# A change to a kernel

A Trainium2 kernel in raw Bass. Each change is traced through the code before it is run; then its result is given, and at the end why.

## The inputs

From the reference program:

~~~python
kernel_name = 'mk_adaln_attn_ffn_d1_seqx_r8_0d362e'
~~~

The reference program's inputs, by name, type and shape:

~~~text
x: float32 [32, 128, 128]
cond_64: float32 [32, 64]
fside_16xSxS_0: float32 [16, 128, 128]
mask_BxS_bk0: bool [32, 128]
L0_cond_wt: float32 [8, 128]
L0_cond_wg: float32 [8, 64]
L0_cond_w_gate: float32 [8, 128, 64]
L0_cond_w_up: float32 [8, 128, 64]
L0_cond_w_down: float32 [8, 64, 128]
L0_cond_sw_gate: float32 [128, 128]
L0_cond_sw_up: float32 [128, 128]
L0_cond_sw_down: float32 [128, 128]
L0_attn_ln_g: float32 [128]
L0_attn_ln_b: float32 [128]
L0_attn_in_proj_w: float32 [512, 128]
L0_attn_conv_w: float32 [256, 1, 4]
L0_attn_conv_b: float32 [256]
L0_attn_x_proj_w: float32 [40, 256]
L0_attn_dt_proj_w: float32 [256, 8]
L0_attn_dt_proj_b: float32 [256]
L0_attn_A_log: float32 [256, 16]
L0_attn_D: float32 [256]
L0_attn_out_proj_w: float32 [128, 256]
L0_cond2_g_in: float32 [128]
L0_cond2_null_attn_bias: float32 [16]
L0_cond2_Wq: float32 [128, 1024]
L0_cond2_Wkv: float32 [128, 128]
L0_cond2_Wo: float32 [1024, 128]
L0_cond2_g_out: float32 [128]
L0_ffn_router_W: float32 [128, 15]
L0_ffn_router_b: float32 [15]
L0_ffn_sW1: float32 [128, 128]
L0_ffn_sb1: float32 [128]
L0_ffn_sW2: float32 [128, 128]
L0_ffn_sb2: float32 [128]
L0_ffn_eW1: float32 [15, 128, 128]
L0_ffn_eb1: float32 [15, 128]
L0_ffn_eW2: float32 [15, 128, 128]
L0_ffn_eb2: float32 [15, 128]
~~~

## The kernel

This version passes the check below. Parts that the changes do not touch are left out, as marked.

~~~python
from contextlib import ExitStack
import concourse.bass as bass
from concourse import mybir
ALU = mybir.AluOpType
ACT = mybir.ActivationFunctionType
AX = mybir.AxisListType
F32 = mybir.dt.float32
BF16 = mybir.dt.bfloat16
U8 = mybir.dt.uint8
P = 128
GB = 4
T = GB * P
EPS = 1e-5
NEG = -1.0e30
TAPS = 4
NS = 16
NH, DH = 16, 64
EA, KA = 8, 2
ED, KD = 15, 3
DTR = 8
LEAK = 0.01
CLAMP = 30.0
WORK = 5
SENT = -1.0
def head_at(pos):
    quad, j = divmod(pos, 4)
    return 8 * (quad // 2) + 2 * j + quad % 2
class Steps:
    def __init__(self, sem, names):
        self.sem, self.names, self.no, self.next = sem, names, {n: i for i, n in enumerate(names)}, 0
        assert len(self.no) == len(names)
    def done(self, name):
        assert self.names[self.next] == name, (self.names[self.next], name)
        self.next = (self.next + 1) % len(self.names)
        return self.sem, 1
    def at(self, name, g=0):
        return self.sem, g * len(self.names) + self.no[name] + 1
class WorkBanks:
    def __init__(self, uses, before=()):
        n = len(uses)
        assert len(set(uses)) == n and n >= WORK
        self.last = uses[-WORK:]
        self.bank = {u: (i - n) % WORK for i, u in enumerate(uses)}
        self.prev = {}
        holder = {i: (u, True) for i, u in enumerate(before)}
        for u in uses:
            self.prev[u] = holder.get(self.bank[u])
            holder[self.bank[u]] = (u, False)
SHIFT = {"mix": 3, "pre": 2, "scan": 2, "att": 1, "ffn": 0}
# ... lines 50 to 75 left out
      for item in [("scan", f"h{s}"), *a, ("scan", f"d{s}"), *b, ("scan", f"r{s}"), *c]],
# ... lines 77 to 113 left out
DVE_STEPS = {
    "mix": {"lgA": ["lg"], "router": router_steps(KA), **{f"m{k}": [f"lk{k}", f"gu{k}", f"h{k}"] for k in range(4)}, "m4": ["lk4", "h4"],
            "norm": NORM_V},
    "pre": {"bc": ["bc_r", "bc_lo"], "d": ["cl0", "cl1"], "sp": ["de0", "de1", "du"]},
    "scan": {"start": ["drive0"], **{f"h{s}": [f"state{s}"] for s in range(NS)},
             **{f"d{s}": [f"drive{s + 1}"] for s in range(NS - 1)}, **{f"r{s}": [f"read{s}"] for s in range(NS)}},
# ... lines 120 to 122 left out
    "ffn": {"norm": NORM_V, "lgD": ["lg"], "router": router_steps(KD), **{f"e{e}": [f"c{e}"] for e in range(ED)}, "fin": ["out"]},
}
POOL_STEPS = {
    "pre": {"xy": ["xy"]},
# ... lines 127 to 133 stand in the diff
    return [step for st, item in SCHEDULE if st == stage for step in table[stage].get(item, [])]
def body_uses(stages):
    return [(st, u) for st, item in SCHEDULE if st in stages and st != "scan"
            for u in PE_STEPS[st].get(item, []) if not u.startswith("acc")]
def mixture_block_kernel(nc, A, out):
    x, cond_64, fside, mask = A["x"], A["cond_64"], A["fside_16xSxS_0"], A["mask_BxS_bk0"]
    NB = x.shape[0]
    NG = NB // GB
    assert x.shape[1] == P and x.shape[2] == P and NB % GB == 0
    with ExitStack() as ctx:
        def sb(name, shape, dt=F32):
            return ctx.enter_context(nc.sbuf_tensor(name, shape, dt))
        def sem(name):
            return ctx.enter_context(nc.semaphore(name))
        work = [ctx.enter_context(nc.psum_tensor(f"work{i}", [P, 512], F32)) for i in range(WORK)]
# ... lines 149 to 151 left out
        ident = sb("ident", [P, P])
        ident_bf = sb("ident_bf", [P, P], BF16)
        ones_row = sb("ones_row", [1, P])
        ones_bf = sb("ones_bf", [P, P], BF16)
        eps_col = sb("eps_col", [P, 1])
        sel_bc = sb("sel_bc", [96, 32], BF16)
        sel_a = sb("sel_a", [3 * EA, EA, 64], BF16)
        sel_d = sb("sel_d", [P, ED], BF16)
        w_gate = sb("w_gate", [P, EA, 64])
        w_up = sb("w_up", [P, EA, 64])
        w_down = sb("w_down", [P, 4, P])
        sw_gate = sb("sw_gate", [P, P])
        sw_up = sb("sw_up", [P, P])
        sw_down = sb("sw_down", [P, P])
        wt_n = sb("wt_n", [EA, P])
        wg_n = sb("wg_n", [EA, 64])
        cond_n = sb("cond_n", [NB, 64])
        wt_t = sb("wt_t", [P, EA])
        wg_t = sb("wg_t", [64, EA])
        cond_t = sb("cond_t", [64, NB])
        cond_logits = sb("cond_logits", [P, NB, EA])
        conv_w = sb("conv_w", [P, 2, TAPS])
        conv_t = sb("conv_t", [P, TAPS, 2, P])
        res_t = sb("res_t", [P, 2, P])
        out_t = sb("out_t", [P, 2, P])
        xp_t = sb("xp_t", [P, 2, 104])
        dtw_t = sb("dtw_t", [104, 2, P])
        a_neg = sb("a_neg", [P, 2, NS])
        cols = sb("cols", [P, 12])
        conv_b, dt_b, d_skip = cols[:, 0:2], cols[:, 2:4], cols[:, 4:6]
        ln_g, ln_b, g_in, g_out, sb1, sb2 = (cols[:, i:i + 1] for i in range(6, 12))
        w_q = sb("w_q", [P, NH * DH])
        w_k2 = sb("w_k2", [P, 2, DH])
        w_vn = sb("w_vn", [P, DH + NH])
        null_sum = sb("null_sum", [P, NH])
        null_v = sb("null_v", [P, 1])
        vn_row = sb("vn_row", [1, DH + NH])
        w_o = sb("w_o", [P, 8, P])
        o_row = sb("o_row", [1, P])
        bias = sb("bias", [P, NH, P])
        mask_u8 = sb("mask_u8", [P, T], U8)
        r_w = sb("r_w", [P, ED])
        r_b = sb("r_b", [1, ED])
        f_w1 = sb("f_w1", [P, ED, P])
        f_w2 = sb("f_w2", [P, ED, P])
        fs_w1 = sb("fs_w1", [P, P])
        fs_w2 = sb("fs_w2", [P, P])
        f_b1 = sb("f_b1", [P, ED])
        eb2_p = sb("eb2_p", [3 * ED, 3, P], BF16)
        x_n = sb("x_n", [P, GB, P])
        x_t = sb("x_t", [P, T])
        stats = {st: sb(f"stats_{st}", [P, GB, 6]) for st in ("mix", "att", "ffn")}
        mv = {st: sb(f"mv_{st}", [P, GB, 2]) for st in ("mix", "att", "ffn")}
        rstd = {st: sb(f"rstd_{st}", [P, GB]) for st in ("mix", "att", "ffn")}
        xn_n = {st: sb(f"xn_n_{st}", [P, GB, P]) for st in ("mix", "att", "ffn")}
# ... lines 207 to 212 left out
        pr = {"mix": sb("pr_mix", [P, GB, 16]), "ffn": sb("pr_ffn", [P, GB, 24])}
# ... lines 214 to 217 left out
        cw3 = {st: sb(f"cw3_{st}", [P, GB, P], BF16) for st in both}
        cw3_t = {"mix": sb("cw3_t_mix", [3 * EA, T], BF16), "ffn": sb("cw3_t_ffn", [3 * ED, T], BF16)}
# ... lines 220 to 223 left out
        xn_t = sb("xn_t", [P, GB, TAPS - 1 + P])
# ... lines 225 to 231 left out
        decay = sb("decay", [P, 2, 2 * T])
        chain = sb("chain", [P, 3, 2 * T])
# ... lines 234 to 239 left out
        v_a = sb("v_a", [P, GB, DH + 1])
        s_null = sb("s_null", [P, GB, NH])
        key_mask = sb("key_mask", [P, T], BF16)
        sc = sb("sc", [P, 2, NH, P])
# ... lines 244 to 246 left out
        den = sb("den", [P, NH])
        o_n = sb("o_n", [P, NH, DH])
        o_t = sb("o_t", [P, 8, P])
        a_n = sb("a_n", [P, GB, P])
        xf_t = sb("xf_t", [P, T])
        fh = sb("fh", [P, 4, T])
        ff_t = fh[:, 0, :]
# ... lines 254 to 276 stand in the diff
        pe_mix, pe_pre, pe_scan, pe_att, pe_ffn = (pe_s[st] for st in STAGES)
        act_mix, act_pre, act_scan, act_att, act_ffn = (act_s[st] for st in STAGES)
# ... lines 279 to 286 stand in the diff
            **{f"wide{k}": (dve_mix, f"h{k}") for k in range(4)},
            "moe": (act_mix, "y"), "xnT": (act_mix, "xnT"),
            **{u: (act_pre, u) for u in ("u0", "u1", "r0", "r1")},
# ... lines 290 to 293 left out
            **{f"{w}_{b}": (act_att, f"{w}_{b}") for b in range(GB) for w in ("t0", "t1", "t2", "t3", "o0", "o1", "wo")},
            **{f"pv{i}_{b}": (dve_att, f"on{i}_{b}") for b in range(GB) for i in range(3)},
            "xfT": (act_ffn, "xfT"), "lgD": (dve_ffn, "lg"), "cwD": (act_ffn, "cw3"), "z15": (act_ffn, "h15"),
# ... lines 297 to 316 stand in the diff
            for i in range(LOOP[1], NG):
                body(i, banks_of[i], stages_of(i))
        block = ctx.enter_context(nc.Block())
        def row(ap):
            return ap.rearrange("(a n) -> a n", a=1)
        ip = A["L0_attn_in_proj_w"]
# ... lines 323 to 382 stand in the diff
                    if not first(g):
                        sp.wait_ge(*dve_att.at("mask", g - 1))
                    sp.dma_start(mask_u8[:], mask[bass.ds(g * GB, GB), :].rearrange("(o b) s -> o (b s)", o=1)
                                 .to_broadcast([P, T])).then_inc(mask_loaded, 16)
                if "mix" in stages:
                    g = i + SHIFT["mix"]
                    if not first(g):
                        sp.wait_ge(*pool_pre.at("xy", g - 1))
                    sp.dma_start(x_n[:], x[bass.ds(g * GB, GB), :, :].rearrange("b s d -> s b d")
                                 ).then_inc(x_loaded, 16)
                if "ffn" in stages:
                    g = i + SHIFT["ffn"]
# ... lines 395 to 413 stand in the diff
                for stage, item in SCHEDULE:
                    if stage not in stages or item not in POOL_STEPS.get(stage, {}):
                        continue
                    g = i + SHIFT[stage]
                    if item == "xy":
# ... lines 419 to 422 left out
                        pool.tensor_tensor(xy[:], x_n[:], y_n[:], ALU.add).then_inc(*pool_pre.done("xy"))
                    elif stage == "scan":
                        s = int(item[1:])
                        if s == 1:
# ... lines 427 to 429 left out
                            pool.tensor_tensor(y_sum[:], chain[:, 0, :], chain[:, 1, :],
                                               ALU.add).then_inc(*pool_scan.done("y1"))
                        else:
                            pool.wait_ge(*pool_scan.at(f"y{s - 1}", g))
                            pool.wait_ge(*dve_scan.at(f"read{s}", g))
                            pool.tensor_tensor(y_sum[:], y_sum[:], chain[:, s % 3, :],
                                               ALU.add).then_inc(*pool_scan.done(f"y{s}"))
                    else:
                        b = int(item[1:])
                        s = b % 2
                        pool.wait_ge(*dve_att.at(f"mn_{b}", g))
                        pool.tensor_tensor(p_null[:, s, :], s_null[:, b, :], smax[:, s, :],
# ... lines 442 to 478 stand in the diff
                act.activation(rstd[stage][:], mv[stage][:, :, 1], ACT.Ln, bias=eps_col[:]).then_inc(*mine.done("lnv"))
                act.wait_ge(*mine.at("lnv", g))
                act.activation(rstd[stage][:], rstd[stage][:], ACT.Exp, scale=-0.5).then_inc(*mine.done("rstd"))
            def weights_t(stage, use, n, src, g):
                act.wait_ge(*pe_s[stage].at(use, g))
                act.activation(cw3_t[stage][:], src[:].bitcast(BF16)[0:n, 0:T], copy).then_inc(*act_s[stage].done("cw3"))
            def mix(item, g, out_of):
                if item == "xT":
                    act.wait_ge(*pe_mix.at("xT", g))
                    act.activation(x_t[:], out_of("xT")[:], copy).then_inc(*act_mix.done("xT"))
                elif item == "router":
                    act.wait_ge(*dve_mix.at("ls", g))
                    act.activation(pr["mix"][:, :, 0:EA], lg["mix"][:, :, 0:EA], ACT.Exp,
                                   scale=0.5).then_inc(*act_mix.done("exp"))
# ... lines 493 to 513 left out
            def pre(item, g, out_of):
                if item in ("su0", "su1"):
# ... lines 516 to 519 left out
                    act.activation(u_c[:, h, :], out_of(f"u{h}")[:], ACT.Silu,
                                   bias=conv_b[:, h:h + 1]).then_inc(*act_pre.done(f"u{h}"))
# ... lines 522 to 554 left out
            def att(item, g, out_of):
# ... lines 556 to 560 left out
                elif item[0] == "q":
                    k = int(item[1:])
                    act.wait_ge(*pe_att.at(f"q{k}", g))
                    act.activation(q_t[:, k, :], out_of(f"q{k}")[:], copy,
                                   scale=DH ** -0.5).then_inc(*act_att.done(f"q{k}"))
# ... lines 566 to 595 left out
            def ffn(item, g, out_of):
# ... lines 597 to 611 left out
                elif item == "z15":
                    act.wait_ge(*pe_ffn.at("z15", g))
                    act.activation(fh[:, 3, :], out_of("z15")[:], ACT.Relu, bias=sb1).then_inc(*act_ffn.done("h15"))
                elif item in FFN_EXPERTS:
# ... lines 616 to 621 left out
                    act.activation(fh[:, e % 3, :], out_of(f"z{e}")[:], ACT.Relu,
                                   bias=f_b1[:, e:e + 1]).then_inc(*act_ffn.done(f"h{e}"))
                elif item == "fin":
                    act.wait_ge(*pe_ffn.at("acc14", g))
                    act.activation(ff_t, ffn_sum[:], ACT.Identity, bias=sb2).then_inc(*act_ffn.done("ff"))
            todo = {"mix": mix, "pre": pre, "scan": scan, "att": att, "ffn": ffn}
            def body(i, banks, stages):
# ... lines 629 to 669 stand in the diff
                    dve.bn_stats(stats[stage][:, b, :], src[:, b, :]).then_inc(*mine.done(f"st{b}"))
                dve.wait_ge(*mine.at(f"st{GB - 1}", g))
                dve.memset(gap[:, gaps:gaps + 1], 0.0)
                for b in range(GB):
                    dve.bn_aggr(mv[stage][:, b, :], stats[stage][:, b, :]).then_inc(*mine.done(f"mv{b}"))
                dve.wait_ge(*others.at("rstd", g))
                for b in range(GB):
                    dve.tensor_scalar(xn_n[stage][:, b, :], src[:, b, :], mv[stage][:, b, 0:1], rstd[stage][:, b:b + 1],
                                      ALU.subtract, ALU.mult).then_inc(*mine.done(f"xn{b}"))
            def router(stage, g, E, K, gaps):
# ... lines 680 to 684 left out
                dve.tensor_reduce(mx_[:], lg_[:, :, 0:E], AX.X, ALU.max).then_inc(*mine.done("mx"))
# ... lines 686 to 699 left out
                dve.tensor_tensor(cw_[:, :, 0:E], pr_[:, :, 0:E], rest_[:, :, 0:E], ALU.subtract).then_inc(*mine.done("sel"))
# ... lines 701 to 724 left out
                    dve.tensor_tensor(lg["mix"][:, :, 0:EA], out_of("lgA")[:, 0:GB * EA].rearrange("p (b e) -> p b e", b=GB),
                                      cond_logits[:, bass.ds(g * GB, GB), :], ALU.add).then_inc(*dve_mix.done("lg"))
# ... lines 727 to 854 left out
            def ffn(item, g, out_of):
# ... lines 856 to 860 left out
                    dve.tensor_copy(lg["ffn"][:, :, 0:ED],
                                    out_of("lgD")[:, 0:GB * ED].rearrange("p (b e) -> p b e", b=GB)
                                    ).then_inc(*dve_ffn.done("lg"))
                elif item == "router":
                    router("ffn", g, ED, KD, 5)
                elif item in FFN_EXPERTS:
# ... lines 867 to 869 left out
                    dve.tensor_tensor(fh[:, e % 3, :], fh[:, e % 3, :], out_of(f"cw{e}")[:],
                                      ALU.mult).then_inc(*dve_ffn.done(f"c{e}"))
                elif item == "fin":
                    dve.wait_ge(*pe_ffn.at("fin", g))
                    dve.wait_ge(*act_ffn.at("keep", g))
                    dve.tensor_tensor(x2_kept[:], out_of("fin")[:].rearrange("p (b d) -> p b d", b=GB), x2_kept[:],
                                      ALU.add).then_inc(*dve_ffn.done("out"))
            todo = {"mix": mix, "pre": pre, "scan": scan, "att": att, "ffn": ffn}
            def body(i, banks, stages):
# ... lines 879 to 933 stand in the diff
                for b in range(GB):
                    ins = pe.transpose(seq(o, b), src[:, b, :], ident[:])
                return ins
            def parts_to_rows(o, parts):
                for b in range(GB):
                    ins = pe.transpose(o[:].bitcast(BF16)[:, b * P:(b + 1) * P], parts[:, b, :], ident_bf[:])
# ... lines 940 to 942 left out
            def mix(item, g, claim):
                if item == "xT":
                    pe.wait_ge(x_loaded, 16 * (g + 1))
                    to_features(claim("xT"), x_n).then_inc(*pe_mix.done("xT"))
# ... lines 947 to 1100 left out
            def ffn(item, g, claim):
# ... lines 1102 to 1122 left out
                elif item == "acc-1":
# ... lines 1124 to 1129 left out
                    pe.matmul(ffn_sum[:], fs_w2[:], fh[:, 3, :], start=False, stop=False).then_inc(*pe_ffn.done("acc-1"))
                elif item in FFN_EXPERTS:
                    e = int(item[1:])
                    product(claim(f"z{e}"), f_w1[:, e, :], xf_t[:]).then_inc(*pe_ffn.done(f"z{e}"))
# ... lines 1134 to 1137 left out
                elif item == "acc14":
                    accumulate(ED - 1)
                elif item == "fin":
                    o = claim("fin")
                    pe.wait_ge(*act_ffn.at("ff", g))
                    for b in range(GB):
                        ins = pe.transpose(seq(o, b), seq(ff_t, b), ident[:])
# ... lines 1145 to 1159 stand in the diff
    from concourse import mybir as _mybir
    from concourse.bass_utils import run_bass_kernel_spmd as _run
    nc = _bacc.Bacc("TRN2", target_bir_lowering=False, num_devices=1)
    arrays, args = {}, {}
    for name, value in inputs.items():
        a = _np.ascontiguousarray(value)
# ... lines 1166 to 1172 left out
~~~

## The check

Each version is built for the chip and then run in the instruction-level simulator with its race detector on. The run must end, and the outputs must be finite and agree with the reference within bounds. A version can fail by a data race, a semaphore race, a deadlock, NaN or inf, wrong values, a read of memory that it has not written, or a refusal by the build. The simulator fills memory that was never written with NaN and refuses most reads of bytes that still belong to an earlier tile. The race detector takes semaphore waits and drains, with what follows from them, as order. Queue order serves between TensorE's matmuls and transposes, except in the row-tile case below; on another engine it does not order a compute instruction's write after an earlier compute instruction's read, whatever the distance. It also counts as data races, when nothing orders them, two engines on one PSUM bank and 32-partition quadrant, reads included; two matmuls from different row tiles of one tiling mode into one bank and quadrant; and two Pool instructions in which different Q7 cores both read or both write the same 16 partitions, the cores being counted from each operand's start partition. A wait on an engine's compute instruction covers its earlier compute instructions. Most reads of SBUF or PSUM bytes last written under another tensor's name are refused, padding included.

## Change 1, to the kernel above

~~~diff
--- before.py
+++ after.py
@@ -127,7 +127,7 @@
     "scan": {f"r{s}": [f"y{s}"] for s in range(1, NS)},
     "att": {f"S{b}": [f"null_{b}", f"sub_{b}"] for b in range(GB)},
 }
-SETUP_USES = ["s_conv0", "s_conv1", "s_res", "s_out", "s_xp", "s_dt", "s_small", "s_cond", "s_crow"]
+SETUP_USES = {-3: ["s_small", "s_cond"], -2: ["s_conv0", "s_conv1", "s_res", "s_xp", "s_dt"], -1: ["s_out", "s_crow"]}
 def first(g):
     return isinstance(g, int) and g == 0
 def in_order(table, stage):
@@ -254,23 +254,25 @@
         idn = sc[:, 1, 0, :]
         eb2_r, eb_rest = sc[0:3 * ED, 1, 1, :], sc[0:3 * ED, 1, 2, :]
         null_k = sc[:, 1, 3, 0:DH]
+        cond_prod = sc[0:64, 1, 4:6, :].rearrange("p a n -> p (a n)")[:, 0:NB * EA].rearrange("p (b e) -> p b e", b=NB)
+        ones_64 = sc[0:64, 1, 6, :]
+        null_prod = sc[:, 1, 8:16, :].rearrange("p a n -> p (a n)").rearrange("p (h d) -> p h d", h=NH)
         in_n = sc[:, 0, 0:4, :]
         out_n = sc[:, 0, 4:6, :]
         xp_n = sc[0:104, 0, 6:8, :]
         dtw_n = sc[:, 0, 8:10, 0:104]
         conv_sc = chain[:, 0, :].rearrange("p (k h m) -> p k h m", k=TAPS, h=2)
-        null_prod = chain[:, 1, :].rearrange("p (h d) -> p h d", h=NH)
-        loaded = sem("loaded")
+        loaded = [sem(f"loaded{i}") for i in range(3)]
         consts = sem("consts")
         x_loaded = sem("x_loaded")
         mask_loaded = sem("mask_loaded")
         stored = sem("stored")
-        act_set = Steps(sem("act_set"), ["a_exp", "ident_bf", "a_neg", "conv0", "conv1", "res", "out", "xp", "dt",
-                                         "wt", "wg", "cond", "logits", "crow", "eb_hi", "eb_mid"])
-        dve_set = Steps(sem("dve_set"), [f"conv{i}" for i in range(8)]
-                        + ["idn0", "idn1", "sel_bc", "ida0", "ida1", "sel_a", "idd0", "idd1", "sel_d",
-                           "null_p", "null_s"] + [f"wn{i}" for i in range(4)] + ["neg_v", "eb_r", "eb_lo"])
-        pe_set = Steps(sem("pe_set"), list(SETUP_USES))
+        act_set = Steps(sem("act_set"), ["ident_bf", "wt", "wg", "cond", "logits", "a_exp", "a_neg", "conv0", "conv1",
+                                         "res", "xp", "dt", "out", "crow", "eb_hi", "eb_mid"])
+        dve_set = Steps(sem("dve_set"), ["idn0", "idn1", "sel_bc", "ida0", "ida1", "sel_a", "idd0", "idd1", "sel_d", "prod"]
+                        + [f"conv{i}" for i in range(8)] + ["null_p", "null_s"] + [f"wn{i}" for i in range(4)]
+                        + ["neg_v", "eb_r", "eb_lo"])
+        pe_set = Steps(sem("pe_set"), [use for part in SETUP_USES.values() for use in part])
         pe_s, act_s, dve_s, pool_s = (
             {st: Steps(sem(f"{name}_{st}"), in_order(table, st)) for st in STAGES if st in table}
             for name, table in (("pe", PE_STEPS), ("act", ACT_STEPS), ("dve", DVE_STEPS), ("pool", POOL_STEPS)))
@@ -279,8 +281,8 @@
         dve_mix, dve_pre, dve_scan, dve_att, dve_ffn = (dve_s[st] for st in STAGES)
         pool_pre, pool_scan, pool_att = (pool_s[st] for st in ("pre", "scan", "att"))
         released = {
-            **{u: (act_set, n) for u, n in zip(SETUP_USES, ["conv0", "conv1", "res", "out", "xp", "dt", "cond",
-                                                            "logits", "crow"])},
+            **{f"s_{n}": (act_set, n) for n in ("conv0", "conv1", "res", "out", "xp", "dt", "crow")},
+            "s_small": (act_set, "cond"), "s_cond": (act_set, "logits"),
             "xT": (act_mix, "xT"), "lgA": (dve_mix, "lg"), "cwA": (act_mix, "cw3"),
             **{f"gate{k}": (dve_mix, f"lk{k}") for k in range(5)},
             **{f"up{k}": (dve_mix, f"gu{k}") for k in range(4)}, "up4": (dve_mix, "h4"),
@@ -297,20 +299,21 @@
             **{f"z{e}": (act_ffn, f"h{e}") for e in range(ED)}, **{f"cw{e}": (dve_ffn, f"c{e}") for e in range(ED)},
             "fin": (dve_ffn, "out"),
         }
-        set_banks = WorkBanks(SETUP_USES)
         def stages_of(i):
             return tuple(st for st in STAGES if 0 <= i + SHIFT[st] < NG)
         LOOP = (1, NG - 3)
         assert all(stages_of(i) == STAGES for i in range(*LOOP))
         banks_of = {}
-        before = [("set", u) for u in set_banks.last]
+        before = ()
         for i in [*range(-3, LOOP[0] + 1), *range(LOOP[1], NG)]:
             if i == LOOP[0]:
                 assert before == body_uses(STAGES)[-WORK:]
-            banks_of[i] = WorkBanks(body_uses(stages_of(i)), before)
+            banks_of[i] = WorkBanks([("set", u) for u in SETUP_USES.get(i, [])] + body_uses(stages_of(i)), before)
             before = banks_of[i].last
-        def run_bodies(eng, body):
+        def run_bodies(eng, setup, body):
             for i in range(-3, LOOP[0]):
+                if setup and i in SETUP_USES:
+                    setup(i)
                 body(i, banks_of[i], stages_of(i))
             with eng.Fori(*LOOP) as i:
                 body(i, banks_of[LOOP[0]], STAGES)
@@ -323,60 +326,71 @@
         xp = A["L0_attn_x_proj_w"]
         wkv = A["L0_cond2_Wkv"]
         wo = A["L0_cond2_Wo"]
-        loads = [
-            (in_n, ip.rearrange("(t p) f -> p t f", p=P)),
-            (conv_w[:], A["L0_attn_conv_w"].rearrange("(h p) o k -> p h (o k)", p=P)),
-            (w_gate[:], A["L0_cond_w_gate"].rearrange("e h m -> h e m")),
-            (w_up[:], A["L0_cond_w_up"].rearrange("e h m -> h e m")),
-            (w_down[:], A["L0_cond_w_down"].rearrange("e m h -> (e m) h").rearrange("(k p) h -> p k h", p=P)),
-            (sw_gate[:], A["L0_cond_sw_gate"]),
-            (sw_up[:], A["L0_cond_sw_up"]),
-            (sw_down[:], A["L0_cond_sw_down"]),
-            (wt_n[:], A["L0_cond_wt"]),
-            (wg_n[:], A["L0_cond_wg"]),
-            (cond_n[:], cond_64),
-            (out_n, A["L0_attn_out_proj_w"].rearrange("e (h p) -> e h p", h=2)),
-            (a_neg[:], A["L0_attn_A_log"].rearrange("(h p) s -> p h s", p=P)),
-            (w_q[:], A["L0_cond2_Wq"]),
-            (w_k2[:, 0, :], wkv[:, 0:DH]),
-            (w_k2[:, 1, :], wkv[:, 0:DH]),
-            (w_vn[:, 0:DH], wkv[:, DH:2 * DH]),
-            (null_k, cond_64[0:1, :].to_broadcast([P, DH])),
-            (null_v[0:DH, :], cond_64[1, :].rearrange("(p a) -> p a", a=1)),
-            (null_v[DH:P, :], cond_64[1, :].rearrange("(p a) -> p a", a=1)),
-            (vn_row[:, 0:DH], cond_64[1:2, :]),
-            (r_w[:], A["L0_ffn_router_W"]),
-            (r_b[:], row(A["L0_ffn_router_b"])),
-            (f_w1[:], A["L0_ffn_eW1"].rearrange("e d h -> d e h")),
-            (f_w2[:], A["L0_ffn_eW2"].rearrange("e h d -> h e d")),
-            (fs_w1[:], A["L0_ffn_sW1"]),
-            (fs_w2[:], A["L0_ffn_sW2"]),
-            (f_b1[:], A["L0_ffn_eb1"].rearrange("e h -> h e")),
-        ]
-        for i in range(3):
-            loads.append((xp_n[32 * i:32 * i + 2 * NS], xp[DTR:DTR + 2 * NS, :].rearrange("r (h p) -> r h p", h=2)))
-            loads.append((eb2_r[ED * i:ED * i + ED, :], A["L0_ffn_eb2"]))
-        loads.append((xp_n[96:104], xp[0:DTR, :].rearrange("r (h p) -> r h p", h=2)))
-        loads.append((dtw_n[:, :, 96:104], A["L0_attn_dt_proj_w"].rearrange("(h p) r -> p h r", p=P)))
-        for i, name in ((0, "L0_attn_conv_b"), (2, "L0_attn_dt_proj_b"), (4, "L0_attn_D")):
-            loads.append((cols[:, i:i + 2], A[name].rearrange("(h p) -> p h", p=P)))
-        for i, name in ((6, "L0_attn_ln_g"), (7, "L0_attn_ln_b"), (8, "L0_cond2_g_in"), (9, "L0_cond2_g_out"),
-                        (10, "L0_ffn_sb1"), (11, "L0_ffn_sb2")):
-            loads.append((cols[:, i:i + 1], A[name].rearrange("(p a) -> p a", a=1)))
+        loads = {
+            -3: [
+                (wt_n[:], A["L0_cond_wt"]),
+                (wg_n[:], A["L0_cond_wg"]),
+                (cond_n[:], cond_64),
+                (w_gate[:], A["L0_cond_w_gate"].rearrange("e h m -> h e m")),
+                (w_up[:], A["L0_cond_w_up"].rearrange("e h m -> h e m")),
+                (sw_gate[:], A["L0_cond_sw_gate"]),
+                (sw_up[:], A["L0_cond_sw_up"]),
+                (w_down[:], A["L0_cond_w_down"].rearrange("e m h -> (e m) h").rearrange("(k p) h -> p k h", p=P)),
+                (sw_down[:], A["L0_cond_sw_down"]),
+            ],
+            -2: [
+                (in_n, ip.rearrange("(t p) f -> p t f", p=P)),
+                (conv_w[:], A["L0_attn_conv_w"].rearrange("(h p) o k -> p h (o k)", p=P)),
+                (a_neg[:], A["L0_attn_A_log"].rearrange("(h p) s -> p h s", p=P)),
+                *[(xp_n[32 * i:32 * i + 2 * NS], xp[DTR:DTR + 2 * NS, :].rearrange("r (h p) -> r h p", h=2))
+                  for i in range(3)],
+                (xp_n[96:104], xp[0:DTR, :].rearrange("r (h p) -> r h p", h=2)),
+                (dtw_n[:, :, 96:104], A["L0_attn_dt_proj_w"].rearrange("(h p) r -> p h r", p=P)),
+                *[(cols[:, i:i + 2], A[name].rearrange("(h p) -> p h", p=P))
+                  for i, name in ((0, "L0_attn_conv_b"), (2, "L0_attn_dt_proj_b"), (4, "L0_attn_D"))],
+                *[(cols[:, i:i + 1], A[name].rearrange("(p a) -> p a", a=1))
+                  for i, name in ((6, "L0_attn_ln_g"), (7, "L0_attn_ln_b"), (8, "L0_cond2_g_in"), (9, "L0_cond2_g_out"),
+                                  (10, "L0_ffn_sb1"), (11, "L0_ffn_sb2"))],
+            ],
+            -1: [
+                (out_n, A["L0_attn_out_proj_w"].rearrange("e (h p) -> e h p", h=2)),
+                (w_q[:], A["L0_cond2_Wq"]),
+                (w_k2[:, 0, :], wkv[:, 0:DH]),
+                (w_k2[:, 1, :], wkv[:, 0:DH]),
+                (w_vn[:, 0:DH], wkv[:, DH:2 * DH]),
+                (null_k, cond_64[0:1, :].to_broadcast([P, DH])),
+                (null_v[0:DH, :], cond_64[1, :].rearrange("(p a) -> p a", a=1)),
+                (null_v[DH:P, :], cond_64[1, :].rearrange("(p a) -> p a", a=1)),
+                (vn_row[:, 0:DH], cond_64[1:2, :]),
+                (r_w[:], A["L0_ffn_router_W"]),
+                (r_b[:], row(A["L0_ffn_router_b"])),
+                (f_w1[:], A["L0_ffn_eW1"].rearrange("e d h -> d e h")),
+                (f_w2[:], A["L0_ffn_eW2"].rearrange("e h d -> h e d")),
+                (fs_w1[:], A["L0_ffn_sW1"]),
+                (fs_w2[:], A["L0_ffn_sW2"]),
+                (f_b1[:], A["L0_ffn_eb1"].rearrange("e h -> h e")),
+                *[(eb2_r[ED * i:ED * i + ED, :], A["L0_ffn_eb2"]) for i in range(3)],
+            ],
+        }
         for quad in range(4):
             h0 = head_at(4 * quad)
-            loads.append((bias[:, 4 * quad:4 * quad + 4, :], fside[h0:h0 + 7:2, :, :].rearrange("h i j -> i h j")))
-            loads.append((vn_row[:, DH + 4 * quad:DH + 4 * quad + 4], row(A["L0_cond2_null_attn_bias"])[:, h0:h0 + 7:2]))
+            loads[-1].append((bias[:, 4 * quad:4 * quad + 4, :], fside[h0:h0 + 7:2, :, :].rearrange("h i j -> i h j")))
+            loads[-1].append((vn_row[:, DH + 4 * quad:DH + 4 * quad + 4],
+                              row(A["L0_cond2_null_attn_bias"])[:, h0:h0 + 7:2]))
         for pos in range(NH):
             h = head_at(pos)
-            loads.append((w_o[DH * (pos % 2):DH * (pos % 2) + DH, pos // 2, :], wo[h * DH:(h + 1) * DH, :]))
-        ALL_LOADED = 16 * len(loads)
+            loads[-1].append((w_o[DH * (pos % 2):DH * (pos % 2) + DH, pos // 2, :], wo[h * DH:(h + 1) * DH, :]))
+        def all_loaded(part):
+            return loaded[part + 3], 16 * len(loads[part])
         CONSTS = 14
+        BIAS = CONSTS + 1
         @block.sync
         def _(sp):
-            with nc.allow_non_contiguous_dma(reason="vectors of a value a partition, once"):
-                for dst, src in loads:
-                    sp.dma_start(dst, src).then_inc(loaded, 16)
+            def setup(part):
+                with nc.allow_non_contiguous_dma(reason="vectors of a value a partition, once"):
+                    for p in {-3: [-3], -2: [-2, -1], -1: []}[part]:
+                        for dst, src in loads[p]:
+                            sp.dma_start(dst, src).then_inc(loaded[p + 3], 16)
             def body(i, banks, stages):
                 if "att" in stages:
                     g = i + SHIFT["att"]
@@ -395,19 +409,19 @@
                     sp.wait_ge(*dve_ffn.at("out", g))
                     sp.dma_start(out[bass.ds(g * GB, GB), :, :].rearrange("b s d -> s b d"), x2_kept[:]
                                  ).then_inc(stored, 16)
-            run_bodies(sp, body)
+            run_bodies(sp, setup, body)
             sp.wait_ge(stored, 16 * NG)
         @block.gpsimd
         def _(pool):
             pool.memset(ident[:], 0.0).then_inc(consts, 1)
-            for t, v in ((ones_row, 1.0), (ones_bf, 1.0), (eps_col, EPS), (pr["mix"], SENT), (pr["ffn"], SENT),
-                         (xn_t, 0.0), (cw3["mix"], 0.0), (cw3["ffn"], 0.0), (v_a, 1.0), (decay, 0.0)):
-                pool.memset(t[:], v).then_inc(consts, 1)
-            pool.memset(dtw_n[:, :, 0:96], 0.0).then_inc(consts, 1)
             pool.wait_ge(consts, 1)
             pool.affine_select(out=ident[:], in_=ident[:], compare_op=ALU.not_equal, fill=1.0, base=0,
                                pattern=[[-1, P]], channel_multiplier=1).then_inc(consts, 1)
-            pool.wait_ge(loaded, ALL_LOADED)
+            for t, v in ((ones_row[:], 1.0), (ones_64, 1.0), (ones_bf[:], 1.0), (eps_col[:], EPS), (pr["mix"][:], SENT),
+                         (pr["ffn"][:], SENT), (xn_t[:], 0.0), (cw3["mix"][:], 0.0), (cw3["ffn"][:], 0.0), (v_a[:], 1.0),
+                         (decay[:], 0.0), (dtw_n[:, :, 0:96], 0.0)):
+                pool.memset(t, v).then_inc(consts, 1)
+            pool.wait_ge(*all_loaded(-1))
             pool.affine_select(out=bias[:], in_=bias[:], compare_op=ALU.is_ge, fill=NEG, base=0,
                                pattern=[[0, NH], [-1, P]], channel_multiplier=1).then_inc(consts, 1)
             def body(i, banks, stages):
@@ -442,37 +456,42 @@
                                            ALU.subtract).then_inc(*pool_att.done(f"null_{b}"))
                         pool.tensor_tensor(sc[:, s], sc[:, s], smax[:, s, :].unsqueeze(2).to_broadcast([P, NH, P]),
                                            ALU.subtract).then_inc(*pool_att.done(f"sub_{b}"))
-            run_bodies(pool, body)
+            run_bodies(pool, None, body)
         @block.scalar
         def _(act):
             copy = ACT.Copy
             act.preload_act_table_set("natural_log_exp_and_others")
-            act.wait_ge(loaded, ALL_LOADED)
-            act.wait_ge(consts, CONSTS)
-            act.activation(a_neg[:], a_neg[:], ACT.Exp).then_inc(*act_set.done("a_exp"))
-            act.activation(ident_bf[:], ident[:], copy).then_inc(*act_set.done("ident_bf"))
-            act.wait_ge(*act_set.at("a_exp"))
-            act.activation(a_neg[:], a_neg[:], copy, scale=-1.0).then_inc(*act_set.done("a_neg"))
             flat = conv_t[:].rearrange("p k h m -> p (k h m)")
-            for use, step, dst, src in (
-                    ("s_conv0", "conv0", flat[:, 0:512], work[set_banks.bank["s_conv0"]][:]),
-                    ("s_conv1", "conv1", flat[:, 512:1024], work[set_banks.bank["s_conv1"]][:]),
-                    ("s_res", "res", res_t[:].rearrange("p h m -> p (h m)"), work[set_banks.bank["s_res"]][:, 0:256]),
-                    ("s_out", "out", out_t[:].rearrange("p h m -> p (h m)"), work[set_banks.bank["s_out"]][:, 0:256]),
-                    ("s_xp", "xp", xp_t[:].rearrange("p h m -> p (h m)"), work[set_banks.bank["s_xp"]][:, 0:208]),
-                    ("s_dt", "dt", dtw_t[96:104].rearrange("p h m -> p (h m)"),
-                     work[set_banks.bank["s_dt"]][96:104, 0:256]),
-                    ("s_small", "wt", wt_t[:], work[set_banks.bank["s_small"]][:, 0:EA]),
-                    ("s_small", "wg", wg_t[:], work[set_banks.bank["s_small"]][0:64, 128:128 + EA]),
-                    ("s_small", "cond", cond_t[:], work[set_banks.bank["s_small"]][0:64, 256:256 + NB]),
-                    ("s_cond", "logits", cond_logits[:].rearrange("p b e -> p (b e)"),
-                     work[set_banks.bank["s_cond"]][:, 0:NB * EA]),
-                    ("s_crow", "crow", o_row[:], work[set_banks.bank["s_crow"]][0:1, 0:P])):
-                act.wait_ge(*pe_set.at(use))
-                act.activation(dst, src, copy).then_inc(*act_set.done(step))
-            act.activation(eb2_p[:, 0, :], eb2_r, copy).then_inc(*act_set.done("eb_hi"))
-            act.wait_ge(*dve_set.at("eb_r"))
-            act.activation(eb2_p[:, 1, :], eb_rest, copy).then_inc(*act_set.done("eb_mid"))
+            copies = {
+                -3: [("s_small", "wt", wt_t[:], (slice(0, P), slice(0, EA))),
+                     ("s_small", "wg", wg_t[:], (slice(0, 64), slice(128, 128 + EA))),
+                     ("s_small", "cond", cond_t[:], (slice(0, 64), slice(256, 256 + NB))),
+                     ("s_cond", "logits", cond_logits[:].rearrange("p b e -> p (b e)"), (slice(0, P), slice(0, NB * EA)))],
+                -2: [("s_conv0", "conv0", flat[:, 0:512], (slice(0, P), slice(0, 512))),
+                     ("s_conv1", "conv1", flat[:, 512:1024], (slice(0, P), slice(0, 512))),
+                     ("s_res", "res", res_t[:].rearrange("p h m -> p (h m)"), (slice(0, P), slice(0, 256))),
+                     ("s_xp", "xp", xp_t[:].rearrange("p h m -> p (h m)"), (slice(0, P), slice(0, 208))),
+                     ("s_dt", "dt", dtw_t[96:104].rearrange("p h m -> p (h m)"), (slice(96, 104), slice(0, 256)))],
+                -1: [("s_out", "out", out_t[:].rearrange("p h m -> p (h m)"), (slice(0, P), slice(0, 256))),
+                     ("s_crow", "crow", o_row[:], (slice(0, 1), slice(0, P)))],
+            }
+            def setup(part):
+                act.wait_ge(*all_loaded(part))
+                if part == -3:
+                    act.wait_ge(consts, CONSTS)
+                    act.activation(ident_bf[:], ident[:], copy).then_inc(*act_set.done("ident_bf"))
+                elif part == -2:
+                    act.activation(a_neg[:], a_neg[:], ACT.Exp).then_inc(*act_set.done("a_exp"))
+                    act.wait_ge(*act_set.at("a_exp"))
+                    act.activation(a_neg[:], a_neg[:], copy, scale=-1.0).then_inc(*act_set.done("a_neg"))
+                for use, step, dst, (rows, columns) in copies[part]:
+                    act.wait_ge(*pe_set.at(use))
+                    act.activation(dst, work[banks_of[part].bank[("set", use)]][rows, columns],
+                                   copy).then_inc(*act_set.done(step))
+                if part == -1:
+                    act.activation(eb2_p[:, 0, :], eb2_r, copy).then_inc(*act_set.done("eb_hi"))
+                    act.wait_ge(*dve_set.at("eb_r"))
+                    act.activation(eb2_p[:, 1, :], eb_rest, copy).then_inc(*act_set.done("eb_mid"))
             def normalise(stage, g):
                 dve, mine = dve_s[stage], act_s[stage]
                 act.wait_ge(*dve.at(f"mv{GB - 1}", g))
@@ -629,41 +648,50 @@
                 for stage, item in SCHEDULE:
                     if stage in stages:
                         todo[stage](item, i + SHIFT[stage], lambda use: work[banks.bank[(stage, use)]])
-            run_bodies(act, body)
+            run_bodies(act, setup, body)
         @block.vector
         def _(dve):
-            dve.wait_ge(loaded, ALL_LOADED)
-            dve.wait_ge(consts, CONSTS)
-            for i in range(8):
-                k, h = divmod(i, 2)
-                dve.tensor_scalar(conv_sc[:, k, h, :], in_n[:, h, :], conv_w[:, h, k:k + 1], None,
-                                  ALU.mult).then_inc(*dve_set.done(f"conv{i}"))
-            for tag, n, sel, width in (("n", 32, sel_bc[:], 0), ("a", EA, sel_a[:], 64), ("d", ED, sel_d[0:3 * ED, :], 0)):
-                dve.tensor_tensor(idn[0:3 * n, 0:n], ident[0:3 * n, 0:n], ident[0:3 * n, n:2 * n],
-                                  ALU.add).then_inc(*dve_set.done(f"id{tag}0"))
-                dve.wait_ge(*dve_set.at(f"id{tag}0"))
-                dve.tensor_tensor(idn[0:3 * n, 32:32 + n], idn[0:3 * n, 0:n], ident[0:3 * n, 2 * n:3 * n],
-                                  ALU.add).then_inc(*dve_set.done(f"id{tag}1"))
-                dve.wait_ge(*dve_set.at(f"id{tag}1"))
-                src = idn[0:3 * n, 32:32 + n]
-                name = {"n": "sel_bc", "a": "sel_a", "d": "sel_d"}[tag]
-                dve.tensor_copy(sel, src.unsqueeze(2).to_broadcast([3 * n, n, width]) if width else src
-                                ).then_inc(*dve_set.done(name))
-                dve.wait_ge(*dve_set.at(name))
-            dve.tensor_tensor(null_prod, w_q[:].rearrange("p (h d) -> p h d", h=NH),
-                              null_k.unsqueeze(1).to_broadcast([P, NH, DH]), ALU.mult).then_inc(*dve_set.done("null_p"))
-            dve.wait_ge(*dve_set.at("null_p"))
-            dve.tensor_reduce(null_sum[:], null_prod, AX.X, ALU.add).then_inc(*dve_set.done("null_s"))
-            dve.wait_ge(*dve_set.at("null_s"))
-            for quad in range(4):
-                h0 = head_at(4 * quad)
-                dve.tensor_scalar(w_vn[:, DH + 4 * quad:DH + 4 * quad + 4], null_sum[:, h0:h0 + 7:2], DH ** -0.5, None,
-                                  ALU.mult).then_inc(*dve_set.done(f"wn{quad}"))
-            dve.tensor_scalar(vn_row[:, 0:DH], vn_row[:, 0:DH], -1.0, None, ALU.mult).then_inc(*dve_set.done("neg_v"))
-            dve.wait_ge(*act_set.at("eb_hi"))
-            dve.tensor_tensor(eb_rest, eb2_r, eb2_p[:, 0, :], ALU.subtract).then_inc(*dve_set.done("eb_r"))
-            dve.wait_ge(*act_set.at("eb_mid"))
-            dve.tensor_tensor(eb2_p[:, 2, :], eb_rest, eb2_p[:, 1, :], ALU.subtract).then_inc(*dve_set.done("eb_lo"))
+            def setup(part):
+                dve.wait_ge(*all_loaded(part))
+                {-3: setup_mix, -2: setup_scan, -1: setup_last}[part]()
+            def setup_mix():
+                dve.wait_ge(consts, CONSTS)
+                for tag, n, sel, width in (("n", 32, sel_bc[:], 0), ("a", EA, sel_a[:], 64), ("d", ED, sel_d[0:3 * ED, :], 0)):
+                    dve.tensor_tensor(idn[0:3 * n, 0:n], ident[0:3 * n, 0:n], ident[0:3 * n, n:2 * n],
+                                      ALU.add).then_inc(*dve_set.done(f"id{tag}0"))
+                    dve.wait_ge(*dve_set.at(f"id{tag}0"))
+                    dve.tensor_tensor(idn[0:3 * n, 32:32 + n], idn[0:3 * n, 0:n], ident[0:3 * n, 2 * n:3 * n],
+                                      ALU.add).then_inc(*dve_set.done(f"id{tag}1"))
+                    dve.wait_ge(*dve_set.at(f"id{tag}1"))
+                    src = idn[0:3 * n, 32:32 + n]
+                    name = {"n": "sel_bc", "a": "sel_a", "d": "sel_d"}[tag]
+                    dve.tensor_copy(sel, src.unsqueeze(2).to_broadcast([3 * n, n, width]) if width else src
+                                    ).then_inc(*dve_set.done(name))
+                    dve.wait_ge(*dve_set.at(name))
+                dve.wait_ge(*act_set.at("cond"))
+                dve.tensor_tensor(cond_prod, cond_t[:].unsqueeze(2).to_broadcast([64, NB, EA]),
+                                  wg_t[:].unsqueeze(1).to_broadcast([64, NB, EA]), ALU.mult).then_inc(*dve_set.done("prod"))
+            def setup_scan():
+                for i in range(8):
+                    k, h = divmod(i, 2)
+                    dve.tensor_scalar(conv_sc[:, k, h, :], in_n[:, h, :], conv_w[:, h, k:k + 1], None,
+                                      ALU.mult).then_inc(*dve_set.done(f"conv{i}"))
+            def setup_last():
+                dve.wait_ge(consts, BIAS)
+                dve.tensor_tensor(null_prod, w_q[:].rearrange("p (h d) -> p h d", h=NH),
+                                  null_k.unsqueeze(1).to_broadcast([P, NH, DH]), ALU.mult).then_inc(*dve_set.done("null_p"))
+                dve.wait_ge(*dve_set.at("null_p"))
+                dve.tensor_reduce(null_sum[:], null_prod, AX.X, ALU.add).then_inc(*dve_set.done("null_s"))
+                dve.wait_ge(*dve_set.at("null_s"))
+                for quad in range(4):
+                    h0 = head_at(4 * quad)
+                    dve.tensor_scalar(w_vn[:, DH + 4 * quad:DH + 4 * quad + 4], null_sum[:, h0:h0 + 7:2], DH ** -0.5, None,
+                                      ALU.mult).then_inc(*dve_set.done(f"wn{quad}"))
+                dve.tensor_scalar(vn_row[:, 0:DH], vn_row[:, 0:DH], -1.0, None, ALU.mult).then_inc(*dve_set.done("neg_v"))
+                dve.wait_ge(*act_set.at("eb_hi"))
+                dve.tensor_tensor(eb_rest, eb2_r, eb2_p[:, 0, :], ALU.subtract).then_inc(*dve_set.done("eb_r"))
+                dve.wait_ge(*act_set.at("eb_mid"))
+                dve.tensor_tensor(eb2_p[:, 2, :], eb_rest, eb2_p[:, 1, :], ALU.subtract).then_inc(*dve_set.done("eb_lo"))
             def normalise(stage, src, g, gaps):
                 mine, others = dve_s[stage], act_s[stage]
                 for b in range(GB):
@@ -879,55 +907,51 @@
                 for stage, item in SCHEDULE:
                     if stage in stages:
                         todo[stage](item, i + SHIFT[stage], lambda use: work[banks.bank[(stage, use)]])
-            run_bodies(dve, body)
+            run_bodies(dve, setup, body)
         @block.tensor
         def _(pe):
-            pe.wait_ge(loaded, ALL_LOADED)
-            pe.wait_ge(consts, CONSTS)
-            def set_claim(use):
-                if set_banks.prev[use]:
-                    steps, name = released[set_banks.prev[use][0]]
-                    pe.wait_ge(*steps.at(name))
-                return work[set_banks.bank[use]]
-            for i in range(2):
-                o = set_claim(f"s_conv{i}")
-                pe.wait_ge(*dve_set.at(f"conv{4 * i + 3}"))
-                for j in range(4):
-                    k, h = divmod(4 * i + j, 2)
-                    ins = pe.transpose(o[:, j * P:(j + 1) * P], conv_sc[:, k, h, :], ident[:])
-                ins.then_inc(*pe_set.done(f"s_conv{i}"))
-            o = set_claim("s_res")
-            for h in range(2):
-                ins = pe.transpose(o[:, h * P:(h + 1) * P], in_n[:, 2 + h, :], ident[:])
-            ins.then_inc(*pe_set.done("s_res"))
-            o = set_claim("s_out")
-            for h in range(2):
-                ins = pe.transpose(o[:, h * P:(h + 1) * P], out_n[:, h, :], ident[:])
-            ins.then_inc(*pe_set.done("s_out"))
-            o = set_claim("s_xp")
-            for h in range(2):
-                ins = pe.transpose(o[:, h * 104:(h + 1) * 104], xp_n[:, h, :], ident[0:104, 0:104])
-            ins.then_inc(*pe_set.done("s_xp"))
-            o = set_claim("s_dt")
-            for h in range(2):
-                ins = pe.transpose(o[0:104, h * P:(h + 1) * P], dtw_n[:, h, :], ident[:])
-            ins.then_inc(*pe_set.done("s_dt"))
-            o = set_claim("s_small")
-            pe.transpose(o[:, 0:EA], wt_n[:], ident[0:EA, 0:EA])
-            pe.transpose(o[0:64, 128:128 + EA], wg_n[:], ident[0:EA, 0:EA])
-            pe.transpose(o[0:64, 256:256 + NB], cond_n[:], ident[0:NB, 0:NB]).then_inc(*pe_set.done("s_small"))
-            o = set_claim("s_cond")
-            pe.wait_ge(*act_set.at("cond"))
-            for b in range(NB):
-                ins = pe.matmul(o[:, b * EA:(b + 1) * EA], cond_t[:, b:b + 1].to_broadcast([64, P]), wg_t[:],
-                                start=True, stop=True)
-            ins.then_inc(*pe_set.done("s_cond"))
-            o = set_claim("s_crow")
-            for k in range(8):
-                ins = pe.matmul(o[0:1, 0:P], null_v[:], w_o[:, k, :], start=(k == 0), stop=(k == 7))
-            ins.then_inc(*pe_set.done("s_crow"))
-            pe.wait_ge(*act_set.at("eb_mid"))
-            pe.wait_ge(*dve_set.at("eb_lo"))
+            def take(i, banks, stage, use):
+                if banks.prev[(stage, use)]:
+                    (before, name), between = banks.prev[(stage, use)]
+                    steps, step = released[name]
+                    pe.wait_ge(*steps.at(step, 0 if before == "set" else i + SHIFT[before] - between))
+                return work[banks.bank[(stage, use)]]
+            def transposes(part, use, items):
+                o = set_claim(part, use)
+                for dst, src, n in items(o):
+                    ins = pe.transpose(dst, src, ident[0:n, 0:n])
+                ins.then_inc(*pe_set.done(use))
+            def set_claim(part, use):
+                return take(part, banks_of[part], "set", use)
+            def setup(part):
+                pe.wait_ge(*all_loaded(part))
+                if part == -3:
+                    pe.wait_ge(consts, CONSTS)
+                    transposes(part, "s_small", lambda o: ((o[:, 0:EA], wt_n[:], EA), (o[0:64, 128:128 + EA], wg_n[:], EA),
+                                                           (o[0:64, 256:256 + NB], cond_n[:], NB)))
+                    o = set_claim(part, "s_cond")
+                    pe.wait_ge(*dve_set.at("prod"))
+                    pe.matmul(o[:, 0:NB * EA], ones_64, cond_prod.rearrange("p b e -> p (b e)"), start=True,
+                              stop=True).then_inc(*pe_set.done("s_cond"))
+                elif part == -2:
+                    for i in range(2):
+                        pe.wait_ge(*dve_set.at(f"conv{4 * i + 3}"))
+                        transposes(part, f"s_conv{i}", lambda o: [
+                            (o[:, j * P:(j + 1) * P], conv_sc[:, (4 * i + j) // 2, (4 * i + j) % 2, :], P)
+                            for j in range(4)])
+                    transposes(part, "s_res", lambda o: [(o[:, h * P:(h + 1) * P], in_n[:, 2 + h, :], P) for h in range(2)])
+                    transposes(part, "s_xp", lambda o: [(o[:, h * 104:(h + 1) * 104], xp_n[:, h, :], 104)
+                                                        for h in range(2)])
+                    transposes(part, "s_dt", lambda o: [(o[0:104, h * P:(h + 1) * P], dtw_n[:, h, :], P)
+                                                        for h in range(2)])
+                else:
+                    transposes(part, "s_out", lambda o: [(o[:, h * P:(h + 1) * P], out_n[:, h, :], P) for h in range(2)])
+                    o = set_claim(part, "s_crow")
+                    for k in range(8):
+                        ins = pe.matmul(o[0:1, 0:P], null_v[:], w_o[:, k, :], start=(k == 0), stop=(k == 7))
+                    ins.then_inc(*pe_set.done("s_crow"))
+                    pe.wait_ge(*act_set.at("eb_mid"))
+                    pe.wait_ge(*dve_set.at("eb_lo"))
             def seq(t, b):
                 return t[:, b * P:(b + 1) * P]
             def to_features(o, src):
@@ -1145,15 +1169,10 @@
                     ins.then_inc(*pe_ffn.done("fin"))
             todo = {"mix": mix, "pre": pre, "scan": scan, "att": att, "ffn": ffn}
             def body(i, banks, stages):
-                def claim(stage, use):
-                    (before, name), between = banks.prev[(stage, use)]
-                    steps, step = released[name]
-                    pe.wait_ge(*steps.at(step, 0 if before == "set" else i + SHIFT[before] - between))
-                    return work[banks.bank[(stage, use)]]
                 for stage, item in SCHEDULE:
                     if stage in stages:
-                        todo[stage](item, i + SHIFT[stage], lambda use: claim(stage, use))
-            run_bodies(pe, body)
+                        todo[stage](item, i + SHIFT[stage], lambda use: take(i, banks, stage, use))
+            run_bodies(pe, setup, body)
 def kernel(**inputs):
     import numpy as _np
     import concourse.bacc as _bacc
~~~

### Trace

1. The diff, in order.
- `SETUP_USES` becomes a dict of three parts, run before bodies -3, -2 and -1.
- New views of `sc` slot 1: `cond_prod` (rows 4:6), `ones_64` (row 6) and `null_prod` (rows 8:16, moved from `chain`). `loaded` becomes three semaphores.
- `act_set`, `dve_set` and `pe_set` are reordered, `released` is rekeyed, setup uses join `banks_of`, and `run_bodies` takes `setup`.
- The loads split into parts. SP issues -3, then body(-3), then -2 and -1.
- Pool moves the ident select forward, adds the `ones_64` memset and waits for part -1 before the bias select.
- ACT, DVE and PE setups split by part. The logits come from one ones-matmul on `cond_prod`. PE gets `take`.

2. Consts count. Before: ident memset 1, ten memsets, `dtw_n`, ident select and bias select make 14. Now: memset 1, select 1 and twelve memsets (`ones_row`, `ones_64`, `ones_bf`, `eps_col`, two `pr`, `xn_t`, two `cw3`, `v_a`, `decay`, `dtw_n`) make 14, and the bias select is 15. `pool.wait_ge(consts, 1)` now follows one increment only. DVE's `setup_last` waits `BIAS`, 15. The counts agree.

3. Step orders. ACT issues ident_bf, wt, wg, cond, logits; then a_exp, a_neg, conv0, conv1, res, xp, dt; then out, crow, eb_hi, eb_mid. That is the new list. DVE issues three selector groups of three, prod, conv0..7, null_p, null_s, wn0..3, neg_v, eb_r, eb_lo, also as listed. PE issues s_small, s_cond; s_conv0, s_conv1, s_res, s_xp, s_dt; s_out, s_crow. `done` asserts hold.

4. Banks. For part -3, `before` is empty, so `prev` is None for the first five uses and `take` skips the wait. At i = -2 a setup use whose holder was a mix use gives g = -2 + 3 - 1 = 0, which is right. A "set" holder uses g = 0. The assertion before the loop compares body uses only, and no setup part exists at i = 0 or 1. This closes.

5. New logits operands. `cond_prod` is [64, NB, 8] in 256 columns. It is written by DVE after `act_set.at("cond")`, which covers wt and wg too. PE waits `prod`, and `ones_64` is covered by consts 14. The sum over 64 partitions of cond times wg equals the old product. `null_prod` has 8*128 = 1024 = 16*64 elements, clear of `null_k` in row 3. Both matmul operands start at partition 0 of SBUF. Legal.

6. Is `cond_logits` ordered before DVE's `lg`? DVE used to wait `eb_mid`; now it waits only `cond`. ACT does logits before its mix copy `xT`, and PE's router product must consume `x_t`, produced by that later ACT step. Its explicit wait is left out, but an order through `xT` would cover both the logits and `wt_t`.

7. Could the loads deadlock? Pool sits on part -1 before any body. SP issues those loads after body(-3), whose x load has `first(g)` true and so no wait. The SP wait on `xy` for g = 0 comes in body(-2), after all loads are issued. No cycle appears.

8. Which body first reads each part? With `SHIFT` mix 3, pre and scan 2, att 1, ffn 0, body(-3) runs mix at g = 0, body(-2) adds pre and scan, and body(-1) adds att. Part -3 holds the mixture's weights. Part -2 holds `in_n`, `conv_w`, `a_neg`, `xp_n`, `dtw_n` and every piece of `cols`, including `(6, "L0_attn_ln_g"), (7, "L0_attn_ln_b")`. Att weights and r_w, f_w1, f_w2 are in -1, early enough.

9. Are `ln_g` and `ln_b` needed before part -2 is waited for? The normalisation on DVE is `ALU.subtract, ALU.mult` with mean and rstd only, and gives `xn_n`. The convolution weights are `in_n` times `conv_w`, transposed, and `res_t` is `in_n` transposed, so neither carries the gain. The `u` activation takes only `bias=conv_b[:, h:h + 1]`. Gain and bias must therefore enter where the feature-major `xn_t` is filled, with features on partitions so that a [P, 1] column fits. The release map gives `"xnT": (act_mix, "xnT")`: an ACT step of the mix stage, run in body(-3) at g = 0. The activation line itself is left out, but the printed algebra leaves the affine no other place.

10. What orders that read after the DMAs? ACT in setup(-3) waits `loaded[0]` at 16*9 = 144 and consts 14. PE and DVE wait the same part. The `cols` loads increment `loaded[1]`, whose first wait on any of these engines is in setup(-2), after body(-3). SP starts those loads straight after the x load and waits for nothing. The x load's own semaphore does not help: those DMAs are issued later, and the Trainium skill's DMA page says that only a DMA's full completion semaphore shows its data landed. The old code waited `ALL_LOADED` on every engine before any body. So the DMA write of `cols[:, 6:8]` and ACT's read at `xnT` have no order.

11. Does it surface as unwritten memory instead? The router and the expert groups m0..m4 precede or accompany the norm in mix, while the column DMAs follow a short queue of loads. The bytes have probably landed by then, leaving the race itself to be reported.

12. Second place: PE in part -2 no longer waits for ACT's copies of `conv_t`, `res_t`, `xp_t` and `dtw_t`; the removed `eb_mid` wait covered them. PE's u0 needs `xn_t` of g = 0, made before setup(-2). The cover depends on intervening waits, such as the next mix `xT` or the bank claims, in a schedule left out. Open, and a race as well if uncovered.

13. `sc` slot 0 reuse: the scores of att come after PE's `s_out` transposes on PE's queue, so a consumer waiting on a score matmul covers them. `conv_sc` in `chain` is likewise read by PE before any scan product. These hold.

14. Weighing. Counts, banks and step orders are sound. The strongest fault is the layer-norm columns, read in body(-3) while their loads belong to part -2, unordered on every schedule. The forecast is a data race between the DMA into `cols` and ACT's read of it, with an unwritten read as the less likely first report.

Verdict before the run: it fails with a data race (chance of passing: 19 in 100).

### Result

The version failed with a data race.

~~~text
RaceCondition: Single-core race (core 0)
READ(cols) without proper synchronization with prior op WRITE(cols) that updates loaded1 to 208, but this READ only waited on loaded1 >= 0. The prior op is SDMA packets on HWDGE queue of SP (qSPDynamicHW) engines 0,1,2,3,4,5,6,7,8,9,10,11,12,13,14,15 (#22 on engine 0).
Prior Instruction I-74 :  SP DMACopy out=[dt.float32@cols_set+7:[[12, 128], [1, 1]]] in=[dt.float32@in_L0_attn_ln_b_dram_set:[[1, 128], [1, 1]]] queue=qSPDynamicHW mode=Copy oob_is_err=True cce_op=AluOpType.bypass single_packet=False ant_dge_precooked=True  update:S[loaded1]+=16
Current Instruction I-646 : ACT Activation wait:S[pe_mix]>=19 out=[dt.float32@xn_t_set+3:[[524, 128], [131, 4], [1, 128]]] in=[dt.float32@work4_set:[[512, 128], [1, 512]], dt.float32@cols_set+7:[[12, 128], [1, 1]], dt.float32@cols_set+6:[[12, 128], [1, 1]], 0] func=ActivationFunctionType.Identity  update:S[act_mix]++1
~~~

## Trying a fix

Steps 9 and 10 found this race: ACT's I-646 reads `cols` 6 and 7; I-74, the thirteenth part -2 load, takes loaded1 to 208. Both columns need part -3's wait. Step 12's lost cover on ACT's copies is likely the same slip; PE should wait for `dt`.

~~~diff
--- before.py
+++ after.py
@@ -338,4 +338,6 @@
                 (w_down[:], A["L0_cond_w_down"].rearrange("e m h -> (e m) h").rearrange("(k p) h -> p k h", p=P)),
                 (sw_down[:], A["L0_cond_sw_down"]),
+                (ln_g, A["L0_attn_ln_g"].rearrange("(p a) -> p a", a=1)),
+                (ln_b, A["L0_attn_ln_b"].rearrange("(p a) -> p a", a=1)),
             ],
             -2: [
@@ -350,5 +352,5 @@
                   for i, name in ((0, "L0_attn_conv_b"), (2, "L0_attn_dt_proj_b"), (4, "L0_attn_D"))],
                 *[(cols[:, i:i + 1], A[name].rearrange("(p a) -> p a", a=1))
-                  for i, name in ((6, "L0_attn_ln_g"), (7, "L0_attn_ln_b"), (8, "L0_cond2_g_in"), (9, "L0_cond2_g_out"),
+                  for i, name in ((8, "L0_cond2_g_in"), (9, "L0_cond2_g_out"),
                                   (10, "L0_ffn_sb1"), (11, "L0_ffn_sb2"))],
             ],
@@ -945,4 +947,5 @@
                     transposes(part, "s_dt", lambda o: [(o[0:104, h * P:(h + 1) * P], dtw_n[:, h, :], P)
                                                         for h in range(2)])
+                    pe.wait_ge(*act_set.at("dt"))
                 else:
                     transposes(part, "s_out", lambda o: [(o[:, h * P:(h + 1) * P], out_n[:, h, :], P) for h in range(2)])
~~~

Part -3 now has 11 loads, so its wait is 176, computed from the list; ACT passes it before `xnT`. Part -2 has 16 loads. The `dt` wait follows the PE transposes that ACT's copies need, so it closes no cycle, and it covers all four transposed weights. The remaining risk is a reader in the left-out lines of body(-3) or body(-2), or a buffer reuse there, that the first race hid. A pass is the likelier outcome. Chance of passing: 77 in 100.

The patched version passed the check.

The run confirms that the two columns are ordered once `loads[-3]` carries them; nothing was run on a chip. The forecast's "Part -2 has 16 loads" is false: 17 less two is 15. The wait is computed from the list, so nothing breaks. The `dt` wait rests on left-out lines and no run tested it alone. It may add order beyond need.

## Why change 1 failed

The deciding rule is on the Trainium skill's DMA page: only the full completion increment shows that a DMA's data landed. Before the change, `act.wait_ge(loaded, ALL_LOADED)` stood ahead of every body and protected ACT's read. PE's own wait for part -2 also comes after body(-3), so a wait on PE there lends no order. On a chip ACT could read stale columns, so harm is possible; not run.

The trace in hindsight. The forecast of the trace was right. Steps 8 to 10 decided it. Step 9 inferred the activation from algebra because its line is left out; the message confirms it. Step 6 rested on left-out waits, and step 11's "probably landed" was a guess; the race was indeed what was reported.

Step 12 is false in "the removed `eb_mid` wait": it was moved to part -1 and still stands there. It no longer precedes body(-2), so the doubt stands. In the patched version the `dt` wait at the end of part -2 covers conv0, conv1, res, xp and dt, so that doubt is gone. Whether the failing version raced there is not shown: its message reports only the race on `cols`, and no run had the moved loads without the wait.

Step 10 is loose in "on every engine": SP, which issues the loads, never waited for `ALL_LOADED`; Pool, ACT, DVE and PE did, so its conclusion about ACT's read holds.

To carry over. When one wait for all setup loads is split by pipeline stage, list each piece of a packed tensor such as `cols` with the first stage that reads it, and check that the read is ordered after that piece's full completion count, by the reader's own wait or through another engine that waited for it.
